# A change to a kernel

A Trainium2 kernel in Tile for eight cores. Each change is traced through the code before it is run; then its result is given, and at the end why.

## The reference

~~~python
import numpy as np
import jax
import jax.numpy as jnp
def _softmax(x, axis=-1):
    return jax.nn.softmax(x, axis=axis)
def _gelu(x):
    return jax.nn.gelu(x, approximate=True)
def _silu(x):
    return jax.nn.silu(x)
def _sigmoid(x):
    return jax.nn.sigmoid(x)
def _layernorm(x, axis=-1, eps=1e-05):
    m = jnp.mean(x, axis=axis, keepdims=True)
    v = jnp.var(x, axis=axis, keepdims=True)
    return (x - m) / jnp.sqrt(v + eps)
def _scatter_add(tgt, idx, src, axis=0):
    return tgt.at[idx].add(src)
def _segment_sum(src, seg, n):
    return jax.ops.segment_sum(src, seg, n)
kernel_name = 'mk_adj_resnorm_d2_adj_r2_e969e7'
def setup_float32(seed: int=0):
    np.random.seed(seed)
    _w = jnp.asarray
    def _rec_inputs():
        import jax
        import jax.numpy as jnp
        _gk = jax.random.key(0)
        x = -0.0002928 + 1 * jax.random.normal(jax.random.fold_in(_gk, 1), (8, 1024, 128), jnp.float32)
        _w = (1.0 + jnp.arange(1024, dtype=jnp.float32)) ** (-0.5)
        _w = _w / _w.mean()
        _pij = jnp.clip(0.00195312 * _w[:, None] * _w[None, :], 0.0, 1.0)
        _a = jax.random.uniform(jax.random.fold_in(_gk, 2), (8, 1024, 1024)) < _pij
        _af = _a.astype(jnp.float32)
        adj = _af
        return (x, adj)
    x, adj = _rec_inputs()
    def _L0_gnn_setup():
        import jax, jax.numpy as jnp
        import numpy as np
        H = 128
        EPS_RENORM = 1e-10
        EPS_LN = 1e-12
        key = jax.random.key(0)
        ks = jax.random.split(key, 10)
        B, N = (8, 1024)
        hidden_state = jax.random.normal(ks[0], (B, N, H), dtype=jnp.float32)
        adjacency_matrix = jax.random.randint(ks[1], (B, N, N), 0, 2).astype(jnp.float32)
        def lin(kw, kb):
            W = jax.random.normal(kw, (H, H), dtype=jnp.float32) * (2.0 / (H + H)) ** 0.5
            bound = 1.0 / np.sqrt(H)
            b = jax.random.uniform(kb, (H,), minval=-bound, maxval=bound, dtype=jnp.float32)
            return (W, b)
        Wl, bl = lin(ks[2], ks[3])
        Ws, bs = lin(ks[4], ks[5])
        Wr, br = lin(ks[6], ks[7])
        ln_w = jnp.ones((H,), dtype=jnp.float32)
        ln_b = jnp.zeros((H,), dtype=jnp.float32)
        return {'hidden_state': hidden_state, 'adjacency_matrix': adjacency_matrix, 'Wl': Wl, 'bl': bl, 'Ws': Ws, 'bs': bs, 'Wr': Wr, 'br': br, 'ln_w': ln_w, 'ln_b': ln_b}
    _L0_gnn_all = _L0_gnn_setup()
    _L0_gnn_in = {k: v for k, v in _L0_gnn_all.items() if k in ('Wl', 'bl', 'Ws', 'bs', 'Wr', 'br', 'ln_w', 'ln_b')}
    del _L0_gnn_all
    def _L1_gnn_setup():
        import jax, jax.numpy as jnp
        import numpy as np
        B, N, C_IN, C_OUT = (8, 1024, 128, 128)
        key = jax.random.key(0)
        k1, k2, k3 = jax.random.split(key, 3)
        x = jax.random.normal(k1, (B, N, C_IN), dtype=jnp.float32)
        adj = jax.random.uniform(k2, (B, N, N), dtype=jnp.float32)
        limit = float(np.sqrt(6.0 / (C_IN + C_OUT)))
        weight = jax.random.uniform(k3, (C_IN, C_OUT), minval=-limit, maxval=limit, dtype=jnp.float32)
        bias = jnp.zeros((C_OUT,), dtype=jnp.float32)
        return {'x': x, 'adj': adj, 'weight': weight, 'bias': bias}
    _L1_gnn_all = _L1_gnn_setup()
    _L1_gnn_in = {k: v for k, v in _L1_gnn_all.items() if k in ('weight', 'bias')}
    del _L1_gnn_all
    return {'x': x, 'adj': adj, 'L0_gnn_Wl': _L0_gnn_in['Wl'], 'L0_gnn_bl': _L0_gnn_in['bl'], 'L0_gnn_Ws': _L0_gnn_in['Ws'], 'L0_gnn_bs': _L0_gnn_in['bs'], 'L0_gnn_Wr': _L0_gnn_in['Wr'], 'L0_gnn_br': _L0_gnn_in['br'], 'L0_gnn_ln_w': _L0_gnn_in['ln_w'], 'L0_gnn_ln_b': _L0_gnn_in['ln_b'], 'L1_gnn_weight': _L1_gnn_in['weight'], 'L1_gnn_bias': _L1_gnn_in['bias']}
def reference_float32(x, adj, L0_gnn_Wl, L0_gnn_bl, L0_gnn_Ws, L0_gnn_bs, L0_gnn_Wr, L0_gnn_br, L0_gnn_ln_w, L0_gnn_ln_b, L1_gnn_weight, L1_gnn_bias):
    import jax
    import jax.numpy as jnp
    def _L0_gnn_ref(hidden_state, adjacency_matrix, Wl, bl, Ws, bs, Wr, br, ln_w, ln_b):
        import jax, jax.numpy as jnp
        import numpy as np
        H = 128
        EPS_RENORM = 1e-10
        EPS_LN = 1e-12
        B, N, Hd = hidden_state.shape
        temper = Hd ** 0.5
        u = jnp.einsum('bnh,bmh->bnm', hidden_state, hidden_state) / temper
        scores = jax.nn.softmax(u, axis=-1)
        delta = scores * adjacency_matrix
        att = delta / (jnp.sum(delta, axis=2, keepdims=True) + EPS_RENORM)
        i = jnp.arange(N)[:, None]
        j = jnp.arange(N)[None, :]
        att_left = jnp.where(j > i, att, 0.0)
        att_self = jnp.where(j == i, att, 0.0)
        att_right = jnp.where(j < i, att, 0.0)
        h_left = hidden_state @ Wl.T + bl
        h_self = hidden_state @ Ws.T + bs
        h_right = hidden_state @ Wr.T + br
        ctx = jnp.einsum('bnm,bmh->bnh', att_left, h_left) + jnp.einsum('bnm,bmh->bnh', att_self, h_self) + jnp.einsum('bnm,bmh->bnh', att_right, h_right)
        mu = jnp.mean(ctx, axis=-1, keepdims=True)
        var = jnp.mean((ctx - mu) ** 2, axis=-1, keepdims=True)
        o = ln_w * ((ctx - mu) / jnp.sqrt(var + EPS_LN)) + ln_b
        return jax.nn.relu(o)
    def _L1_gnn_ref(x, adj, weight, bias):
        import jax, jax.numpy as jnp
        import numpy as np
        B, N, C_IN, C_OUT = (8, 1024, 128, 128)
        d_inv_sqrt = (jnp.sum(adj, axis=-1) + 1e-05) ** (-0.5)
        adj_norm = d_inv_sqrt[..., :, None] * adj * d_inv_sqrt[..., None, :]
        support = jnp.einsum('bni,io->bno', x, weight)
        return jnp.einsum('bnm,bmo->bno', adj_norm, support) + bias
    x = _layernorm(x + _L0_gnn_ref(x, adj, L0_gnn_Wl, L0_gnn_bl, L0_gnn_Ws, L0_gnn_bs, L0_gnn_Wr, L0_gnn_br, L0_gnn_ln_w, L0_gnn_ln_b), axis=-1)
    x = _layernorm(x + _L1_gnn_ref(x, adj, L1_gnn_weight, L1_gnn_bias), axis=-1)
    return x
_drawn_inputs = setup_float32
def setup_float32(seed=0):
    import zlib
    import numpy as np
    out = dict(_drawn_inputs(seed))
    spreads = {'L0_gnn_ln_w': (1.0, 0.2), 'L0_gnn_ln_b': (0.0, 0.1), 'L1_gnn_bias': (0.0, 0.1)}
    factors = {'L0_gnn_bl': 3.313, 'L0_gnn_bs': 8.0}
    for name, (base, spread) in spreads.items():
        noise = np.random.default_rng([zlib.crc32(name.encode()), seed]).standard_normal(out[name].shape)
        drawn = base * np.exp(spread * noise) if base else spread * noise
        out[name] = jnp.asarray(drawn.astype(out[name].dtype))
    for name, factor in factors.items():
        out[name] = (out[name] * factor).astype(out[name].dtype)
    return out
def setup_inputs():
    return {k: jnp.asarray(v).astype(jnp.bfloat16) for k, v in setup_float32(0).items()}
def reference(**inputs):
    out = reference_float32(**{k: v.astype(jnp.float32) for k, v in inputs.items()})
    return jax.tree.map(lambda v: v.astype(jnp.bfloat16), out)
~~~

## The kernel

This version passes the check below.

~~~python
from concourse import mybir
from concourse.libnrt import PhysicalAddress, get_dma_mask_from_physical, logical_to_physical_core_id
BF = mybir.dt.bfloat16
F32 = mybir.dt.float32
I32 = mybir.dt.int32
AF = mybir.ActivationFunctionType
ALU = mybir.AluOpType
ET = mybir.EngineType
SCALE = 128.0 ** -0.5
Z_LIMIT_BITS = 0x53000000
def input_shard_spec():
    c = ("core_a", "core_b", "hbm")
    return {"x": (c, None, None), "adj": (c, None, None)}
BOOST = {
    "d1": 2.3, "Pb3": -3.8, "E20": -1.3, "Sp3": -6.2, "ep": -1.7, "Xb0": 1.1, "Xb2": -1.8, "h7":
    -5.8, "E21": -1.4, "Z3": -5.5, "res3": -3.7, "bd0": 7.3, "bd1": 6.4, "pm3": -0.5, "pm2": -4.5,
    "res0": -7.3, "bd2": 0.4, "res1": 4.4, "Z1": 1.1, "Pb1": -3.0, "deg2": -4.9, "hc4": -0.4, "rr2":
    -2.0, "Pc2": -4.2, "wt": -1.5, "ry2": 3.3, "X00": -4.1, "deg0": 4.2, "res2": -0.4, "Pb0": -3.1,
    "Xb1": -7.9, "X01": 1.9, "h2": 5.5, "Z0": -7.4, "xb2": -7.6, "xb0": 0.5, "var1": 6.2, "g51":
    0.5, "gw3": 6.8, "hc1": 6.4, "xb3": 4.3, "g31": 6.5, "g40": 3.3, "g10": 3.3, "E11": -0.9, "g41":
    -1.3, "g20": 1.2, "y2": -7.5, "g30": 0.9, "var3": -0.3, "ln1": 4.0, "Pa0": -1.3, "st1": -3.8,
    "E00": 2.8, "Sp2": 1.7, "cB0": 6.9, "xb1": 4.6, "g42": -0.4, "g73": -5.7, "had1": -0.2, "g23":
    0.5, "g43": 1.3, "tt2": -0.2, "g32": -2.0, "r20": -1.8, "X11": 3.6, "ep1": -0.4, "hc6": 3.1,
    "g50": 2.0, "r2": -1.9, "g22": 0.8, "rr": 1.6, "h5": -0.2, "r3": -0.8, "vl": -4.9, "Sp1": -1.5,
    "Pc3": 1.7, "g21": -1.0, "Pb2": -4.1, "g63": 1.0, "Pc1": -0.9, "had2": -1.1, "r21": -1.5, "hc0":
    2.3, "X21": -3.3, "g53": -1.7, "hc7": -0.1, "sq1": -7.6, "g60": 1.3, "E10": 2.0, "g01": -1.6,
    "var2": 2.6, "r23": -6.5, "o1": 1.1, "deg1": 1.0, "var0": 2.0, "cA3": -4.2, "Pa2": 3.2, "B":
    0.4, "gw": -5.0, "g12": -4.3, "gw2": -4.9, "d3": 1.9, "ry1": 1.9, "Pa1": -1.6, "rs1": 1.7,
    "rr3": 0.3, "g11": -0.7, "o2": 4.6, "g70": 5.5, "X30": 0.1, "tt1": 1.2, "h3": 0.9, "E01": 6.4,
    "g02": 1.8, "G0": 6.8, "Xb3": -5.6, "Pc0": 1.1, "o0": -0.4, "gw1": 1.2, "h0": 2.0, "zd3": 0.6,
    "cB3": -6.1, "cA1": -7.7, "st3": 3.4, "y1": 0.9, "X20": 1.7, "ln3": 0.9, "sq2": 1.9, "X31": 0.3,
    "deg3": -0.1, "zd2": -1.9, "hc5": -1.3, "Sp0": -3.0
}
class Planner:
    def __init__(self, slots):
        self.items, self.by, self.slots, self.goal = [], {}, slots, {}
    def add(self, name, eng, dur, fn, deps=(), alloc=None, free=None, at=0.0):
        self.by[name] = len(self.items)
        self.items.append((name, eng, dur, fn, tuple(deps), alloc, free, at))
    def lat(self, d, i):
        a, b = self.items[d][1], self.items[i][1]
        if a == b:
            return 0.0 if a == "PE" else 0.14
        return 0.16 if a in ("ACT", "DVE") else 0.2
    def order(self, boost=()):
        n = len(self.items)
        deps = [[self.by[d] for d in it[4]] for it in self.items]
        prio = [it[2] + self.goal.get(it[0], -6.0 if self.goal else 0.0) for it in self.items]
        for i in reversed(range(n)):
            for d in deps[i]:
                assert d < i, (self.items[i][0], self.items[d][0])
                prio[d] = max(prio[d], self.items[d][2] + self.lat(d, i) + prio[i])
        for name, v in dict(boost).items():
            if name in self.by:
                prio[self.by[name]] += v
        end, start, free_at = {}, {}, {}
        clock = {it[1]: 0.0 for it in self.items}
        slots = {k: [(0.0, i) for i in range(v)] for k, v in self.slots.items()}
        self.slot = {}
        todo, out = set(range(n)), []
        while todo:
            best = None
            for i in todo:
                name, eng, dur, fn, _, alloc, free, at = self.items[i]
                if any(d not in end for d in deps[i]):
                    continue
                if alloc and not slots[alloc]:
                    continue
                t = max([at, clock[eng]] + [end[d] + self.lat(d, i) for d in deps[i]])
                if alloc:
                    t = max(t, min(slots[alloc])[0])
                key = (t, -prio[i], i)
                if best is None or key < best[0]:
                    best = (key, i)
            assert best is not None, [self.items[i][0] for i in sorted(todo)]
            (t, _, _), i = best
            name, eng, dur, fn, _, alloc, free, at = self.items[i]
            if alloc:
                k = min(slots[alloc])
                slots[alloc].remove(k)
                self.slot[name] = k[1]
            start[i], end[i] = t, t + dur
            clock[eng] = t + dur
            if free:
                slots[self.items[self.by[free]][5]].append((t + dur + 0.18, self.slot[free]))
            todo.remove(i)
            out.append(i)
        out.sort(key=lambda i: (start[i], i))
        self.span = max([end[self.by[k]] + v for k, v in self.goal.items()] or end.values())
        self.start = {self.items[i][0]: start[i] for i in out}
        return [(self.items[i][0], self.items[i][3]) for i in out]
def kernel(tc, ins, outs):
    nc = tc.nc
    x, adj, out = ins["x"], ins["adj"], outs[0]
    with tc.sbuf_pool(name="sb", bufs=1) as pool, \
            tc.psum_pool(name="ps", bufs=1) as ps, \
            tc.manual_schedule(engines={ET.PE, ET.DVE, ET.Activation, ET.Pool, ET.SP}):
        def mm(dst, lhsT, rhs, start=False, **kw):
            nc.tensor.matmul(dst, lhsT=lhsT, rhs=rhs, start=start, stop=True, skip_group_check=True, **kw)
        xT = pool.tile([128, 1024], BF, name="xT")
        nc.sync.dma_start_transpose(out=xT[:].rearrange("p (o n) -> p o n", o=1), in_=x[0])
        w4 = pool.tile([128, 4, 128], BF, name="w4")
        cols = pool.tile([128, 4], BF, name="cols")
        lnw = pool.tile([128, 128], BF, name="lnw")
        lnb = pool.tile([128, 1], BF, name="lnb")
        lnbf = pool.tile([128, 2], F32, name="lnbf")
        xTb = pool.tile([128, 1024], F32, name="xTb")
        ip = pool.tile([128, 128], I32, name="ip")
        ic = pool.tile([128, 128], I32, name="ic")
        nc.gpsimd.iota(ip[:], pattern=[[0, 128]], base=0, channel_multiplier=1)
        nc.gpsimd.iota(ic[:], pattern=[[1, 128]], base=0, channel_multiplier=0)
        nc.sync.dma_start(out=w4[:, 0], in_=ins["L0_gnn_Wl"][:, :])
        nc.scalar.dma_start(out=w4[:, 1], in_=ins["L0_gnn_Ws"][:, :])
        nc.scalar.dma_start(out=w4[:, 2], in_=ins["L0_gnn_Wr"][:, :])
        nc.scalar.preload_act_table_set("natural_log_exp_and_others")
        for i, n in enumerate(["L0_gnn_bl", "L0_gnn_bs", "L0_gnn_br"]):
            nc.gpsimd.dma_start(out=cols[:, i:i + 1], in_=ins[n].rearrange("(p o) -> p o", o=1))
        adjq = []
        for q in range(4):
            t = pool.tile([128, 8, 256], BF, name=f"adjq{q}")
            nc.sync.dma_start_transpose(out=t[:], in_=adj[0, q * 256:(q + 1) * 256, :])
            adjq.append(t)
        nc.scalar.dma_start(out=w4[:, 3], in_=ins["L1_gnn_weight"][:, :])
        nc.gpsimd.dma_start(out=lnw[:], in_=ins["L0_gnn_ln_w"][:].partition_broadcast(128))
        nc.gpsimd.dma_start(out=lnb[:], in_=ins["L0_gnn_ln_b"].rearrange("(p o) -> p o", o=1))
        nc.gpsimd.dma_start(out=cols[:, 3:4], in_=ins["L1_gnn_bias"].rearrange("(p o) -> p o", o=1))
        ones = pool.tile([128, 256], BF, name="ones")
        jw = pool.tile([1, 1], F32, name="jw")
        eps5 = pool.tile([128, 1], F32, name="eps5")
        nc.vector.memset(ones[:], 1.0)
        nc.vector.memset(eps5[:], 1e-5)
        nc.vector.tensor_tensor(out=ip[:], in0=ip[:], in1=ic[:], op=ALU.bitwise_and)
        for s in (4, 2, 1):
            nc.vector.scalar_tensor_tensor(out=ip[:], in0=ip[:], scalar=s, in1=ip[:], op0=ALU.logical_shift_right, op1=ALU.bitwise_xor)
        nc.vector.tensor_scalar(out=ip[:], in0=ip[:], scalar1=1, scalar2=None, op0=ALU.bitwise_and)
        had_c = pool.tile([128, 128], BF, name="had_c")
        had_r = pool.tile([128, 128], BF, name="had_r")
        nc.vector.tensor_scalar(out=had_c[:], in0=ip[:], scalar1=-2.0, scalar2=1.0, op0=ALU.mult, op1=ALU.add)
        nc.vector.memset(had_c[:, 0:1], 0.0)
        cen = pool.tile([128, 128], BF, name="cen")
        ident = pool.tile([128, 128], BF, name="ident")
        perm = pool.tile([128, 2, 2, 128], BF, name="perm")
        zsel = pool.tile([128, 4, 128], BF, name="zsel")
        nc.gpsimd.memset(zsel[:], 0.0)
        for g in range(4):
            nc.gpsimd.memset(zsel[32 * g:32 * g + 32, g, 0:1], 1e-16 / 32)
        nc.gpsimd.memset(cen[:], -1.0 / 128)
        nc.gpsimd.affine_select(out=cen[:], in_=cen[:], pattern=[[-1, 128]], compare_op=ALU.not_equal, fill=127.0 / 128, base=0, channel_multiplier=1)
        nc.gpsimd.memset(ident[:], 0.0)
        nc.gpsimd.affine_select(out=ident[:], in_=ident[:], pattern=[[-1, 128]], compare_op=ALU.not_equal, fill=1.0, base=0, channel_multiplier=1)
        nc.gpsimd.memset(perm[:], 0.0)
        for jj in range(2):
            for k2 in range(2):
                nc.gpsimd.affine_select(out=perm[:, jj, k2], in_=perm[:, jj, k2], pattern=[[-2, 128]], compare_op=ALU.not_equal, fill=1.0, base=128 * jj - k2, channel_multiplier=1)
        wt = pool.tile([128, 3, 128], BF, name="wt")
        bias_h = pool.tile([128, 3, 128], F32, name="bias_h")
        bias_g = pool.tile([128, 128], F32, name="bias_g")
        cc2 = pool.tile([128, 2, 128], BF, name="cc2")
        t1 = pool.tile([128, 128], BF, name="t1")
        hc = pool.tile([128, 8, 3, 128], BF, name="hc")
        zpa = pool.tile([128, 4, 64], BF, name="zpa")
        r2 = pool.tile([128, 1], BF, name="r2")
        flag = pool.tile([1, 1], F32, name="flag")
        dsc = pool.tile([128, 2, 8], F32, name="dsc")
        degb = pool.tile([128, 8], BF, name="degb")
        deg = pool.tile([128, 8], F32, name="deg")
        epsd = pool.tile([128, 8], F32, name="epsd")
        bd = pool.tile([128, 8, 128], F32, name="bd")
        Eq = [pool.tile([128, 8, 256], BF, name=f"Eq{q}") for q in range(4)]
        Pq = [pool.tile([128, 8, 256], BF, name=f"Pq{q}") for q in range(4)]
        Sp = pool.tile([128, 8, 128], BF, name="Sp")
        Xb = pool.tile([128, 8, 128], BF, name="Xb")
        outq = [pool.tile([128, 2, 128], BF, name=f"outq{q}") for q in range(4)]
        Dg = pool.tile([128, 8, 128], BF, name="Dg")
        mx = pool.tile([128, 8], BF, name="mx")
        mxf = pool.tile([128, 8], F32, name="mxf")
        mc = pool.tile([128, 2], F32, name="mc")
        every = pool.tile([128, 4, 8, 256], BF, name="every")
        st = {}
        bank = {"E": [ps.tile([128, 4, 256], F32, name=f"E{i}") for i in range(2)],
                "M": [ps.tile([128, 512], F32, name=f"M{i}") for i in range(4)]}
        turn = {"E": 0, "M": 0}
        work = {}
        def psum(kind):
            turn[kind] += 1
            return bank[kind][(turn[kind] - 1) % len(bank[kind])]
        def wk(shape, dt, name):
            if name not in work:
                work[name] = [0] + [pool.tile(shape, dt, name=f"{name}{i}") for i in range(2)]
            work[name][0] ^= 1
            return work[name][1 + work[name][0]]
        warm = bank["M"][0]
        for i in range(12):
            nc.tensor.matmul(warm[:, 0:256], lhsT=ones[:, 0:128], rhs=ones[:], start=True, stop=True)
        nc.vector.tensor_copy(out=jw[:], in_=warm[0:1, 0:1])
        PL = Planner({"E": 2, "M": 4})
        REST = [((2, 7), (7, 8)), ((4, 8), (0, 2)), ((0, 4), (6, 8)), ((1, 6), (0, 1))]
        ADJ_AT = (14.8, 16.9, 19.0, 21.1)
        def tile_m(key):
            st[key] = psum("M")
            return st[key]
        def blk(q):
            return slice(2 * q, 2 * q + 2)
        def f_E(q, hh, shift=False):
            pe = psum("E")
            st["E", q, hh] = pe
            for ii in range(4):
                i = 4 * hh + ii
                mm(pe[:, ii], xT[:, i * 128:(i + 1) * 128], xT[:, q * 256:(q + 1) * 256], start=ii % 2 == 0)
                if shift:
                    for jj in range(2):
                        mm(pe[:, ii, jj * 128:(jj + 1) * 128], ones[:, 0:128], Dg[:, 2 * q + jj])
        def f_X(q, hh):
            nc.scalar.activation(Eq[q][:, 4 * hh:4 * hh + 4], st["E", q, hh][:], AF.Exp, scale=SCALE)
        def f_W():
            pw = tile_m("pw")
            for i in range(3):
                mm(pw[:, i * 128:(i + 1) * 128], w4[:, i], had_c[:], start=i == 0)
        def f_wt():
            nc.scalar.activation(wt[:], st["pw"][:, 0:384].rearrange("p (a b) -> p a b", a=3), AF.Copy, scale=1.0 / 128)
        def f_B():
            pb = tile_m("pb")
            for i in range(3):
                mm(pb[:, i * 128:(i + 1) * 128], cols[:, i:i + 1].to_broadcast([128, 128]), had_c[:], start=i == 0)
        def f_bias():
            nc.vector.tensor_scalar(out=bias_h[:], in0=st["pb"][:, 0:384].rearrange("p (a b) -> p a b", a=3), scalar1=1.0 / 128, scalar2=None, op0=ALU.mult)
            nc.vector.memset(bias_h[:, :, 0:1], 1e-6)
        def f_h(m):
            mm(tile_m(("h", m))[:, 0:384], xT[:, m * 128:(m + 1) * 128], wt[:], start=True)
        def f_hc(m):
            nc.vector.tensor_tensor(out=hc[:, m], in0=st["h", m][:, 0:384].rearrange("p (a b) -> p a b", a=3), in1=bias_h[:], op=ALU.add)
        def f_gw():
            pw2 = tile_m("pw2")
            mm(pw2[:, 0:128], w4[:, 3], cen[:], start=True)
            mm(pw2[:, 128:256], cols[:, 3:4].to_broadcast([128, 128]), cen[:])
        def f_gw1():
            nc.vector.tensor_copy(out=t1[:], in_=st["pw2"][:, 0:128])
            nc.vector.tensor_copy(out=bias_g[:], in_=st["pw2"][:, 128:256])
        def f_gw2():
            mm(st["pw2"][:, 256:384], t1[:], cen[:])
        def f_gw3():
            nc.vector.tensor_copy(out=cc2[:, 0], in_=st["pw2"][:, 256:384])
            nc.vector.tensor_copy(out=cc2[:, 1], in_=cen[:])
        def f_hadr():
            nc.vector.tensor_scalar(out=had_r[:], in0=ip[:], scalar1=-2.0, scalar2=1.0, op0=ALU.mult, op1=ALU.add)
            nc.vector.tensor_tensor(out=had_r[:], in0=had_r[:], in1=lnw[:], op=ALU.mult)
            nc.vector.memset(had_r[0:1, :], 0.0)
        def f_Z(q):
            cz = tile_m(("cz", q))
            for i in range(8):
                for g in range(4):
                    mm(cz[32 * g:32 * g + 32, 256:320], ones[:, 0:32], Eq[q][:, i, 64 * g:64 * g + 64], start=i == 0, tile_position=(0, 32 * g))
        def f_deg(q):
            for kk in range(2):
                for i in range(8):
                    mm(st["cz", q][:, 320 + kk:321 + kk], adjq[q][:, i, kk * 128:(kk + 1) * 128], ones[:, 0:1])
        def f_zd(q):
            nc.vector.tensor_copy(out=zpa[:, q], in_=st["cz", q][:, 256:320])
            nc.vector.tensor_copy(out=deg[:, blk(q)], in_=st["cz", q][:, 320:322])
        def f_d(q):
            lnd = wk([128, 2], F32, name="lnd")
            nc.scalar.activation(lnd[:], deg[:, blk(q)], AF.Ln, bias=eps5[:])
            nc.scalar.activation(dsc[:, 0, blk(q)], lnd[:], AF.Exp, scale=-0.5)
            nc.scalar.activation(dsc[:, 1, blk(q)], lnd[:], AF.Exp, scale=0.5)
        def f_bd(q):
            nc.gpsimd.tensor_copy(out=degb[:, blk(q)], in_=deg[:, blk(q)])
            nc.gpsimd.tensor_tensor(out=bd[:, blk(q)], in0=bias_g[:].unsqueeze(1).to_broadcast([128, 2, 128]), in1=dsc[:, 1, blk(q)].unsqueeze(2).to_broadcast([128, 2, 128]), op=ALU.mult)
        def f_P(q, eng, a, b):
            eng.tensor_tensor(out=Pq[q][:, a:b], in0=Eq[q][:, a:b], in1=adjq[q][:, a:b], op=ALU.mult)
        def f_pm(q):
            pm = wk([128, 3, 2, 128], BF, name="pm")
            st["pm", q] = pm
            dg = Pq[q][:, blk(q)].rearrange("p a (c b) -> p (a c) b", b=128)[:, 0::3]
            for s, (cm, op) in enumerate(((1, ALU.is_gt), (1, ALU.is_equal), (-1, ALU.is_gt))):
                nc.gpsimd.affine_select(out=pm[:, s], in_=dg, pattern=[[0, 2], [-cm, 128]], compare_op=op, fill=0.0, base=0, channel_multiplier=cm)
        def f_cA(q):
            cz = st["cz", q]
            for i in list(range(*REST[q][0])) + list(range(*REST[q][1])):
                mm(cz[:, 0:256], hc[:, i, 2 if i < 2 * q else 0], Pq[q][:, i])
        def f_cB(q):
            n0 = 2 * q
            cz, pm = st["cz", q], st["pm", q]
            mm(cz[:, 128:256], hc[:, n0, 2], Pq[q][:, n0, 128:256])
            mm(cz[:, 0:128], hc[:, n0 + 1, 0], Pq[q][:, n0 + 1, 0:128])
            for g in range(4):
                mm(cz[:, 64 * g:64 * g + 64], zsel[:, g], zpa[:, q])
            for s in range(3):
                for jj in range(2):
                    mm(cz[:, jj * 128:(jj + 1) * 128], hc[:, n0 + jj, s], pm[:, s, jj])
        def f_sq(q):
            st["sq", q] = wk([128, 256], BF, name="sq")
            nc.scalar.activation(st["sq", q][:], st["cz", q][:, 0:256], AF.Square)
        def f_var(q):
            mm(st["cz", q][:, 256:512], ones[:, 0:128], st["sq", q][:], start=True)
        def f_ln(q):
            st["lv", q] = wk([128, 256], F32, name="lv")
            nc.scalar.activation(st["lv", q][:], st["cz", q][:, 256:512], AF.Ln)
        def f_rs(q):
            st["rs", q] = wk([128, 256], F32, name="rs")
            nc.scalar.activation(st["rs", q][:], st["lv", q][:], AF.Exp, scale=-0.5)
        def f_tt(q):
            st["tt", q] = wk([128, 256], BF, name="tt")
            nc.vector.tensor_tensor(out=st["tt", q][:], in0=st["cz", q][:, 0:256], in1=st["rs", q][:], op=ALU.mult)
        def f_had(q):
            cz = st["cz", q]
            mm(cz[:, 0:256], had_r[:], st["tt", q][:], start=True)
        def f_y(q):
            st["y", q] = wk([128, 256], BF, name="yT")
            nc.vector.scalar_tensor_tensor(out=st["y", q][:], in0=st["cz", q][:, 0:256], scalar=lnbf[:, 1:2], in1=xTb[:, q * 256:(q + 1) * 256], op0=ALU.max, op1=ALU.add)
        def f_ry(q):
            ry = tile_m(("ry", q))
            for jj in range(2):
                mm(ry[:, 256 * jj:256 * jj + 256], st["y", q][:, jj * 128:(jj + 1) * 128], cc2[:], start=jj == 0)
        def f_st(q):
            ss = wk([128, 2], F32, name="ss")
            st["ss", q] = ss
            jk = wk([128, 128], BF, name="jk")
            for jj in range(2):
                nc.scalar.activation(jk[:], st["ry", q][:, 256 * jj + 128:256 * jj + 256], AF.Square, scale=128.0 ** -0.5, accum_out=ss[:, jj:jj + 1])
        def f_r2(q):
            st["r2", q] = wk([128, 2], F32, name="r2q")
            nc.scalar.activation(st["r2", q][:], st["ss", q][:], AF.Ln, bias=eps5[:])
            nc.scalar.activation(st["r2", q][:], st["r2", q][:], AF.Exp, scale=-0.5)
        def f_Sp(q):
            sc = wk([128, 2, 2], F32, name="sc")
            st["sc", q] = sc
            nc.vector.tensor_tensor(out=sc[:], in0=st["r2", q][:].unsqueeze(1).to_broadcast([128, 2, 2]), in1=dsc[:, :, blk(q)], op=ALU.mult)
            ry = st["ry", q][:].rearrange("p (a b) -> p a b", a=2)
            nc.vector.tensor_tensor(out=Sp[:, blk(q)], in0=ry[:, :, 0:128], in1=sc[:, 0].unsqueeze(2).to_broadcast([128, 2, 128]), op=ALU.mult)
        def f_Xb(q):
            for jj in range(2):
                nc.vector.scalar_tensor_tensor(out=Xb[:, 2 * q + jj], in0=st["ry", q][:, 256 * jj + 128:256 * jj + 256], scalar=st["sc", q][:, 1, jj:jj + 1], in1=bd[:, 2 * q + jj], op0=ALU.mult, op1=ALU.add)
        def f_G(g):
            t = psum("E")[:, 0:2].rearrange("p a b -> p (a b)") if g < 2 else tile_m(("gm", g))[:]
            st["G", g] = t[:, 0:256].rearrange("p (a b) -> p a b", a=2)
        def f_gcn(j, g):
            for k2 in range(2):
                mm(st["G", g][:, k2], adjq[g][:, j, k2::2], Sp[:, j], start=j == 0 and k2 == 0)
        def f_res(q):
            for k2 in range(2):
                for jj in range(2):
                    mm(st["G", q][64 * jj:64 * jj + 64, k2], perm[:, jj, k2, 64 * jj:64 * jj + 64], Xb[:, 2 * q + jj], tile_position=(0, 64 * jj))
        def f_lnb():
            nc.gpsimd.tensor_copy(out=lnbf[:, 0:1], in_=lnb[:])
            nc.gpsimd.tensor_scalar(out=lnbf[:, 1:2], in0=lnb[:], scalar1=-1.0, scalar2=None, op0=ALU.mult)
        def f_xb(q):
            k = slice(256 * q, 256 * q + 256)
            nc.gpsimd.tensor_scalar(out=xTb[:, k], in0=xT[:, k], scalar1=lnbf[:, 0:1], scalar2=None, op0=ALU.add)
        def f_rr():
            nc.vector.reduce_max(out=r2[:], in_=zpa[:], axis=mybir.AxisListType.XY)
        def f_rr2():
            st["pr"] = tile_m("pr")
            mm(st["pr"][0:1, 128:256], r2[:], ident[:], start=True)
        def f_rr3():
            nc.vector.reduce_max(out=flag[:], in_=st["pr"][0:1, 128:256], axis=mybir.AxisListType.X)
        def f_vl():
            st["unsafe"] = nc.values_load(flag[:].bitcast(I32), engines=[ET.PE, ET.DVE, ET.Activation, ET.Pool], min_val=0, max_val=0x7FFFFFFF)
        def f_ep():
            pd = tile_m("ep")
            for g in range(4):
                for k2 in range(2):
                    for jj in range(2):
                        mm(pd[:, 2 * g + k2:2 * g + k2 + 1], perm[:, jj, k2], degb[:, 2 * g + jj:2 * g + jj + 1], start=g + k2 + jj == 0)
        def f_ep1():
            nc.vector.tensor_scalar(out=epsd[:], in0=st["ep"][:, 0:8], scalar1=1e-5, scalar2=1e-5, op0=ALU.add, op1=ALU.mult)
        s3 = pool.tile([128, 8], F32, name="s3")
        r3 = pool.tile([128, 8], F32, name="r3")
        jkf = pool.tile([128, 128], BF, name="jkf")
        def sq_act(g):
            for k2 in range(2):
                k = 2 * g + k2
                nc.scalar.activation(jkf[:], st["G", g][:, k2], AF.Square, scale=128.0 ** -0.5, accum_out=s3[:, k:k + 1])
            for k in (2 * g, 2 * g + 1):
                nc.scalar.activation(r3[:, k:k + 1], s3[:, k:k + 1], AF.Ln, bias=epsd[:, k:k + 1])
            nc.scalar.activation(r3[:, blk(g)], r3[:, blk(g)], AF.Exp, scale=-0.5)
        def scale_out(g):
            nc.vector.tensor_tensor(out=outq[g][:], in0=st["G", g][:], in1=r3[:, blk(g)].unsqueeze(2).to_broadcast([128, 2, 128]), op=ALU.mult)
        def out_act(g):
            nc.scalar.activation(outq[g][:, 0], st["G", g][:, 0], AF.Copy, scale=r3[:, 2 * g:2 * g + 1])
        def out_dve(g):
            nc.vector.tensor_scalar(out=outq[g][:, 1], in0=st["G", g][:, 1], scalar1=r3[:, 2 * g + 1:2 * g + 2], scalar2=None, op0=ALU.mult)
        from functools import partial as F
        PE, ACT, DVE, POOL = "PE", "ACT", "DVE", "POOL"
        A = PL.add
        for q in range(4):
            for hh in range(2):
                A(f"E{q}{hh}", PE, 0.525, F(f_E, q, hh), at=11.85, alloc="E")
                A(f"X{q}{hh}", ACT, 0.9, F(f_X, q, hh), [f"E{q}{hh}"], free=f"E{q}{hh}")
        A("W", PE, 0.27, f_W, at=12.5, alloc="M")
        A("wt", ACT, 0.38, f_wt, ["W"], free="W")
        A("B", PE, 0.17, f_B, at=12.8, alloc="M")
        A("bias", DVE, 0.6, f_bias, ["B"], free="B")
        for m in range(8):
            A(f"h{m}", PE, 0.17, F(f_h, m), ["wt"], alloc="M")
            A(f"hc{m}", DVE, 0.48, F(f_hc, m), [f"h{m}", "bias"], free=f"h{m}")
        A("hadr", DVE, 0.6, f_hadr, at=15.0)
        A("gw", PE, 0.13, f_gw, at=15.0, alloc="M")
        A("gw1", DVE, 0.4, f_gw1, ["gw"])
        A("gw2", PE, 0.07, f_gw2, ["gw1"])
        A("gw3", DVE, 0.3, f_gw3, ["gw2"], free="gw")
        A("lnb", POOL, 0.26, f_lnb, at=15.0)
        for q in range(4):
            A(f"xb{q}", POOL, 0.75, F(f_xb, q), ["lnb"])
        hall = [f"hc{m}" for m in range(8)]
        for q in range(4):
            ex = [f"X{q}0", f"X{q}1"]
            at = ADJ_AT[q]
            A(f"Pa{q}", DVE, 0.34, F(f_P, q, nc.vector, 2 * q, 2 * q + 2), ex, at=at)
            (a, b), (c, d) = REST[q]
            A(f"Pb{q}", DVE, 0.07 + 0.134 * (b - a), F(f_P, q, nc.vector, a, b), ex, at=at)
            A(f"Pc{q}", POOL, 0.07 + 0.53 * (d - c), F(f_P, q, nc.gpsimd, c, d), ex, at=at)
            A(f"pm{q}", POOL, 1.06, F(f_pm, q), [f"Pa{q}"])
            A(f"Z{q}", PE, 0.36, F(f_Z, q), ex, alloc="M")
            A(f"deg{q}", PE, 0.38, F(f_deg, q), [f"Z{q}"], at=at)
            A(f"zd{q}", DVE, 0.2, F(f_zd, q), [f"deg{q}"])
            A(f"d{q}", ACT, 0.52, F(f_d, q), [f"zd{q}"])
            A(f"cA{q}", PE, 0.79, F(f_cA, q), [f"Pb{q}", f"Pc{q}", f"zd{q}"] + hall)
            A(f"cB{q}", PE, 0.66, F(f_cB, q), [f"cA{q}", f"pm{q}"])
            A(f"sq{q}", ACT, 0.26, F(f_sq, q), [f"cB{q}"])
            A(f"var{q}", PE, 0.13, F(f_var, q), [f"sq{q}"])
            A(f"ln{q}", ACT, 0.27, F(f_ln, q), [f"var{q}"])
            A(f"rs{q}", ACT, 0.31, F(f_rs, q), [f"ln{q}"])
            A(f"tt{q}", DVE, 0.35, F(f_tt, q), [f"rs{q}"])
            A(f"had{q}", PE, 0.13, F(f_had, q), [f"tt{q}", "hadr"])
            A(f"y{q}", DVE, 0.4, F(f_y, q), [f"had{q}", f"xb{q}"], free=f"Z{q}")
            A(f"ry{q}", PE, 0.26, F(f_ry, q), [f"y{q}", "gw3"], alloc="M")
            A(f"st{q}", ACT, 0.54, F(f_st, q), [f"ry{q}"])
            A(f"r2{q}", ACT, 0.43, F(f_r2, q), [f"st{q}"])
        for q in range(4):
            A(f"bd{q}", POOL, 0.7, F(f_bd, q), [f"d{q}", "gw1"])
            A(f"Sp{q}", DVE, 0.54, F(f_Sp, q), [f"r2{q}", f"d{q}"])
            A(f"Xb{q}", DVE, 0.53, F(f_Xb, q), [f"Sp{q}", f"bd{q}"], free=f"ry{q}")
        A("ep", PE, 0.38, f_ep, [f"bd{q}" for q in range(4)], alloc="M")
        A("ep1", DVE, 0.08, f_ep1, ["ep"], free="ep")
        A("rr", DVE, 0.34, f_rr, [f"zd{q}" for q in range(4)])
        A("rr2", PE, 0.08, f_rr2, ["rr"], alloc="M")
        A("rr3", DVE, 0.2, f_rr3, ["rr2"], free="rr2")
        A("vl", DVE, 0.4, f_vl, ["rr3"])
        for g in range(4):
            A(f"G{g}", PE, 0.0, F(f_G, g), ["X30", "X31"] if g < 2 else ["ry3", "ep", "rr2", "cA3"], alloc="E" if g < 2 else "M")
            for j in range(8):
                A(f"g{j}{g}", PE, 0.132, F(f_gcn, j, g), [f"G{g}", f"Sp{j // 2}", f"zd{g}"] + ([f"g0{g}"] if j else []))
            A(f"res{g}", PE, 0.14, F(f_res, g), [f"Xb{g}", f"g0{g}"])
        for g in range(4):
            gg = [f"g{j}{g}" for j in range(8)] + [f"res{g}", "ep1", "vl"]
            A(f"r{g}", ACT, 1.15, F(sq_act, g), gg)
            if g == 3:
                A(f"o{g}a", ACT, 0.26, F(out_act, g), [f"r{g}"])
                A(f"o{g}d", DVE, 0.2, F(out_dve, g), [f"r{g}"])
            else:
                A(f"o{g}", DVE, 0.36, F(scale_out, g), [f"r{g}"])
        for g in range(4):
            PL.goal[f"o{g}" if g < 3 else f"o{g}a"] = -1.25 * g
        order = PL.order(BOOST)
        cut = [n for n, _ in order].index("vl") + 1
        def emit(items):
            for name, fn in items:
                if name in PL.slot:
                    turn[PL.items[PL.by[name]][5]] = PL.slot[name]
                fn()
        emit(order[:cut])
        with tc.If(st["unsafe"] <= Z_LIMIT_BITS, preferred_fallthrough_block=True) as safe:
            emit(order[cut:])
        with safe.Else():
            for k in range(8):
                for c in range(2):
                    pu = psum("M")
                    mm(pu[:], xT[:, k * 128:(k + 1) * 128], xT[:, c * 512:(c + 1) * 512], start=True)
                    nc.vector.reduce_max(out=mc[:, c:c + 1], in_=pu[:], axis=mybir.AxisListType.X)
                nc.vector.reduce_max(out=mx[:, k:k + 1], in_=mc[:], axis=mybir.AxisListType.X)
                nc.vector.tensor_copy(out=mxf[:, k:k + 1], in_=mx[:, k:k + 1])
                nc.vector.tensor_scalar(out=Dg[:, k], in0=ident[:], scalar1=mxf[:, k:k + 1], scalar2=-1.0, op0=ALU.mult, op1=ALU.mult)
            f_gw()
            f_gw1()
            f_gw2()
            f_gw3()
            f_hadr()
            f_W()
            f_wt()
            f_B()
            f_bias()
            f_lnb()
            for m in range(8):
                f_h(m)
                f_hc(m)
            for q in range(4):
                for hh in range(2):
                    f_E(q, hh, True)
                    f_X(q, hh)
                f_Z(q)
                f_deg(q)
                f_zd(q)
                f_d(q)
                f_bd(q)
                f_xb(q)
                f_P(q, nc.vector, 2 * q, 2 * q + 2)
                f_P(q, nc.vector, *REST[q][0])
                f_P(q, nc.gpsimd, *REST[q][1])
                for f in (f_pm, f_cA, f_cB, f_sq, f_var, f_ln, f_rs, f_tt, f_had, f_y, f_ry, f_st, f_r2, f_Sp, f_Xb):
                    f(q)
            f_ep()
            f_ep1()
            for g in range(4):
                f_G(g)
                for j in range(8):
                    f_gcn(j, g)
                f_res(g)
                sq_act(g)
                scale_out(g)
        groups = [(0, 1, 4), (0, 4, 6), (0, 6, 8), (1, 1, 4), (1, 4, 8), (2, 1, 8), (3, 1, 8)]
        with tc.collective(replica_groups=[list(range(8))], shared_outs=[every[:]], sems=len(groups)) as cc:
            for arm in tc.SwitchCoreId([ET.Pool, ET.SP], n=256):
                rank = arm.logical % 8
                if rank:
                    tgt = logical_to_physical_core_id(arm.logical - rank, arm.node_id_4, trn_type="TRN2")
                    pa = PhysicalAddress.from_phys(tgt)
                    mask = get_dma_mask_from_physical(arm.pa.phys, tgt)
                    for (g, lo, hi), sem in zip(groups, cc.sems):
                        if lo <= rank < hi:
                            cc.remote_dma(every[:, g, rank], outq[g][:].rearrange("p a b -> p (a b)"), remote_sem=sem, pid=pa.pnc, routing_id=pa.rid, dma_engine_mask=mask)
                else:
                    cc.wait_entry_barrier(synchronizes=[])
                    done = set()
                    for (g, lo, hi), sem in zip(groups, cc.sems):
                        rows = slice(g * 256, (g + 1) * 256)
                        if g not in done:
                            nc.sync.dma_start(out=out[0, rows, :].rearrange("(p a) f -> p (a f)", a=2), in_=outq[g][:].rearrange("p a b -> p (a b)"))
                            done.add(g)
                        cc.wait_inc(sem, sum(16 if r < 4 else 8 for r in range(lo, hi)), acquire=[every[:, g, lo:hi]])
                        nc.sync.dma_start(out=out[lo:hi, rows, :].rearrange("r (p a) f -> p r (a f)", a=2), in_=every[:, g, lo:hi])
~~~

## The check

Each version is built for the chip and then run in the instruction-level simulator with its race detector on. The run must end, and the outputs must be finite and agree with the reference within bounds. A version can fail by a data race, a semaphore race, a deadlock, NaN or inf, wrong values, a read of memory that it has not written, or a refusal by the build. The simulator fills memory that was never written with NaN and refuses most reads of bytes that still belong to an earlier tile. Tile gives a tile its slot at its first write; tiles of one tag take their slots in the order in which the code first writes them, while other ready work may be reordered; a deadlock over slots is found when the kernel is built.

## Change 1, to the kernel above

~~~diff
--- before.py
+++ after.py
@@ -12,24 +12,22 @@
     c = ("core_a", "core_b", "hbm")
     return {"x": (c, None, None), "adj": (c, None, None)}
 BOOST = {
-    "d1": 2.3, "Pb3": -3.8, "E20": -1.3, "Sp3": -6.2, "ep": -1.7, "Xb0": 1.1, "Xb2": -1.8, "h7":
-    -5.8, "E21": -1.4, "Z3": -5.5, "res3": -3.7, "bd0": 7.3, "bd1": 6.4, "pm3": -0.5, "pm2": -4.5,
-    "res0": -7.3, "bd2": 0.4, "res1": 4.4, "Z1": 1.1, "Pb1": -3.0, "deg2": -4.9, "hc4": -0.4, "rr2":
-    -2.0, "Pc2": -4.2, "wt": -1.5, "ry2": 3.3, "X00": -4.1, "deg0": 4.2, "res2": -0.4, "Pb0": -3.1,
-    "Xb1": -7.9, "X01": 1.9, "h2": 5.5, "Z0": -7.4, "xb2": -7.6, "xb0": 0.5, "var1": 6.2, "g51":
-    0.5, "gw3": 6.8, "hc1": 6.4, "xb3": 4.3, "g31": 6.5, "g40": 3.3, "g10": 3.3, "E11": -0.9, "g41":
-    -1.3, "g20": 1.2, "y2": -7.5, "g30": 0.9, "var3": -0.3, "ln1": 4.0, "Pa0": -1.3, "st1": -3.8,
-    "E00": 2.8, "Sp2": 1.7, "cB0": 6.9, "xb1": 4.6, "g42": -0.4, "g73": -5.7, "had1": -0.2, "g23":
-    0.5, "g43": 1.3, "tt2": -0.2, "g32": -2.0, "r20": -1.8, "X11": 3.6, "ep1": -0.4, "hc6": 3.1,
-    "g50": 2.0, "r2": -1.9, "g22": 0.8, "rr": 1.6, "h5": -0.2, "r3": -0.8, "vl": -4.9, "Sp1": -1.5,
-    "Pc3": 1.7, "g21": -1.0, "Pb2": -4.1, "g63": 1.0, "Pc1": -0.9, "had2": -1.1, "r21": -1.5, "hc0":
-    2.3, "X21": -3.3, "g53": -1.7, "hc7": -0.1, "sq1": -7.6, "g60": 1.3, "E10": 2.0, "g01": -1.6,
-    "var2": 2.6, "r23": -6.5, "o1": 1.1, "deg1": 1.0, "var0": 2.0, "cA3": -4.2, "Pa2": 3.2, "B":
-    0.4, "gw": -5.0, "g12": -4.3, "gw2": -4.9, "d3": 1.9, "ry1": 1.9, "Pa1": -1.6, "rs1": 1.7,
-    "rr3": 0.3, "g11": -0.7, "o2": 4.6, "g70": 5.5, "X30": 0.1, "tt1": 1.2, "h3": 0.9, "E01": 6.4,
-    "g02": 1.8, "G0": 6.8, "Xb3": -5.6, "Pc0": 1.1, "o0": -0.4, "gw1": 1.2, "h0": 2.0, "zd3": 0.6,
-    "cB3": -6.1, "cA1": -7.7, "st3": 3.4, "y1": 0.9, "X20": 1.7, "ln3": 0.9, "sq2": 1.9, "X31": 0.3,
-    "deg3": -0.1, "zd2": -1.9, "hc5": -1.3, "Sp0": -3.0
+    "d1": 1.7, "Pb3": 0.8, "Sp3": 1.7, "ep": -7.0, "Xb0": 4.8, "h7": 2.0, "E21": 0.7, "res3": -0.8,
+    "bd0": -0.1, "pm2": -1.0, "res0": -1.7, "Z1": 0.6, "Pb1": -1.1, "wt": 6.4, "ry2": 5.0, "X00":
+    0.4, "res2": 7.2, "Pb0": -7.2, "Xb1": -5.8, "xb2": -1.6, "var1": -0.8, "xb3": 1.6, "g40": 0.5,
+    "g10": -0.3, "E11": -4.5, "g41": 1.9, "y2": -1.1, "var3": 1.2, "ln1": -6.3, "Pa0": -1.9, "st1":
+    -0.3, "E00": 3.0, "Sp2": -3.3, "g42": 7.9, "g73": 0.5, "had1": -1.9, "g23": -0.4, "g43": -7.7,
+    "tt2": -0.4, "g32": 2.9, "r20": 7.6, "X11": -0.1, "ep1": -1.5, "g50": 2.0, "r2": 7.5, "h5": 1.8,
+    "Pc3": 0.3, "Pb2": 0.1, "Pc1": -1.2, "had2": -0.1, "r21": 1.8, "hc0": 1.1, "X21": -3.1, "g53":
+    -1.1, "g60": 0.2, "g01": 1.2, "var2": 1.7, "r23": 0.1, "deg1": 2.8, "var0": -1.7, "cA3": 7.9,
+    "Pa2": -4.0, "g12": 1.2, "gw2": 5.2, "d3": 1.3, "rs1": -1.2, "rr3": 5.2, "g11": 0.9, "o2": 7.4,
+    "E01": 4.0, "g02": 1.2, "Pc0": 7.4, "h0": -0.9, "zd3": 0.9, "cB3": -2.0, "cA1": -5.9, "st3":
+    -1.2, "y1": 1.7, "ln3": 0.3, "sq2": 0.7, "X31": -4.6, "deg3": -5.8, "hadr": -4.4, "g13": 1.6,
+    "hc3": 0.3, "G2": -4.2, "bd3": -4.1, "y0": -0.1, "g00": -1.2, "ry0": 0.4, "y3": -1.0, "hc2":
+    -2.0, "X10": 4.5, "d0": -6.1, "Z2": -1.2, "pm1": -1.7, "G1": 0.2, "sq3": -1.5, "ry3": -1.2,
+    "h6": 2.0, "lnb": 5.8, "g62": 0.2, "cB2": 1.8, "g71": -1.3, "cB1": 1.3, "tt3": 4.0, "g72": 0.5,
+    "cA2": -1.6, "o3a": 5.9, "tt0": -6.3, "o3d": 1.2, "d2": -0.3, "pm0": 3.5, "h4": 4.2, "rs3":
+    -6.4, "g03": 1.3, "E30": -7.4
 }
 class Planner:
     def __init__(self, slots):
~~~

### Trace

1. The diff has one hunk, the `BOOST` dictionary. It drops names such as `"cB0"`, `"vl"`, `"Z0"`, `"gw"` and `"hc4"`, adds names such as `"pm0"`, `"tt0"`, `"E30"` and `"hadr"`, and alters nearly all the rest. No tile, shape, pool, semaphore or instruction body is edited. What moves is the order returned by `PL.order(BOOST)`, and with it the `PL.slot` banks, the `cut` at `vl`, and the alternation of the `wk` buffers.

2. What a boost does: `prio[self.by[name]] += v` comes after the propagation loop, and the key is `(t, -prio[i], i)`. A boost therefore only breaks ties between items with the same earliest start. Dependencies in `deps` still hold, because an item with `d not in end` is skipped. The final sort is by `(start[i], i)`. Only `G` has zero duration, and its index is below that of its users, so it stays ahead of them.

3. Could the planner run out of slots, so that `assert best is not None` fires? `E` has 2 slots, each freed by its `X`; `G0` and `G1` wait for `X30` and `X31`. `M` has 4. The bad case is four `Z` holding every slot while an `h` still needs one. `Z3` needs both `X3` items, and the E order traced below puts `X30` last, long after all `h` items and `gw` have their slots. `G2` and `G3` wait for `"ry3", "ep", "rr2", "cA3"`, which leaves two slots for any remaining `ry`. No block is found.

4. PSUM bits: does a new order let one `start=True` clear another group? In a `cz` bank, `Z` precedes `deg`, `zd`, `cA`, `cB`, `sq` and `var` by listed dependencies. In a `G` bank every `g{j}{g}` carries `[f"g0{g}"] if j` and `res` carries `g0{g}`, so the clearing matmul is first. The Trainium skill's PSUM page says `first_mm` clears the whole bank in the written quadrants. The later groups here start only after the earlier sums are finished or read, or rely on that clear. This closes.

5. The cut: `vl` has lost its -4.9 and may move earlier. Each `r{g}` lists `"vl"`, so no square or output precedes it. The `Else` arm rebuilds `gw`, `hadr`, `W`, `B`, `lnb`, `h` and every q stage from loaded inputs and constants made before the plan, so any cut is enough for it. With self scores near 11 to 16, the sums of exponentials lie far below the 2^39 in `Z_LIMIT_BITS`; the safe arm runs.

6. The unguarded matter is `wk`. `work[name][0] ^= 1` gives two buffers in call order, and the planner has no edge from a buffer's reader to its third writer. If three `f_pm` calls are emitted before the first `f_cB`, the first mask set is overwritten. Tile would order the accesses, so the result would be wrong values, not a race. Does `"Pb0": -7.2` hold `cA0` and `cB0` back that far?

7. Early plan. `E01` starts at 11.85 and `E00` at 12.375. `W` runs at 12.9 and `B` at 13.17. `wt` (+6.4) beats `X00` at 13.475. `E21` (+0.7) takes the slot at 13.655, then come `E10`, `E20`, `E31`, `E11`, `E30`. The h order is 4, 6, 7, 5; `Z0` is at 15.46; then h1, h2, h3, with `deg0` at 17.38 and h0 at 17.76.

8. DVE: hc4 14.55, hc6 15.03, hc5 15.51, hc7 15.99, hc1 16.47, `Pa0` 16.95 (it beats hc2), hc3 17.29, hc2 17.77, hc0 18.25, `zd0` 18.73 to 18.93. At 18.93 `Pb2` cannot start before 19.0. `gw` went after `Z2` on PE, 18.815 to 18.945, so `gw1` is ready only at 19.145. The tie is `Pb0` (-7.2 on a high base) against `hadr` (-4.4 on a lower one). `Pb0` wins and ends near 19.67. The feared delay does not occur.

9. Then `Z1` and `deg1` go ahead of `cA0`, which runs about 20.59 to 21.38, and `cB0` starts near 21.38. `pm0` was done by about 19.2. DVE goes on with `Pb2`, `Pa1` to 20.62, `zd2`, `zd1`, `Pb1` to about 21.63, `Pb3`, `Pa3` to 22.71, `gw1`, and `Pa2` to about 23.45. POOL runs `Pc2`, `Pc1`, `Pc3`, `pm1` near 22.1, `pm3` near 23.15. The third mask write is thus about 1.8 after `cB0`.

10. The fourth writer, `pm2` near 24.2, reuses the buffer of `pm1`. Is `cB1` emitted before it? `cA1` has -5.9, and PE takes `cA2` at 22.04 and `var0` at 22.83 first. `cA1` then runs 22.96 to 23.75 and `cB1` starts near 23.75. That is ahead by about 0.4, which hand rounding does not make comfortable.

11. Other pairs: `sq` to `var`, `ln` to `rs`, `st` to `r2`. Each reader follows its writer by one short step, while third writers wait for a third q chain, over a microsecond later. `rs` to `tt` with `"tt0": -6.3` has the slack of two whole q chains, as DVE thins out after 25. `Sp` to `Xb` with `"Xb1": -5.8` needs `Xb1` before `Sp3`, which sits at the end of the `ry3` chain with idle DVE time before it.

12. The collective tail reads only `outq` and `every`, and its `groups` and counts are untouched; both arms fill `outq`.

13. Weighing: the riskiest access is the fourth `wk` mask write against `cB1`. The traced starts (23.75 against 24.2) keep it in order, though no dependency does. Everything else is closed by `deps` or by step 4. The forecast is a pass; if it fails, the likely form is wrong values from a reused mask buffer.

Verdict before the run: it passes the check (chance of passing: 66 in 100).

### Result

The version gave wrong values.

~~~text
AssertionError: relative error 2.174103e-01 > 2e-2
assert 0.21741026907302666 < 0.02
~~~

## Trying a fix

The message says only that the output is off by 0.217 against 2e-2. Recounting the plan, DVE runs Sp0 (about 29.7), Sp1 (31.5), rr3, Sp2 (32.2), vl and Xb2 up to about 33.7. By then both Sp3 and Xb1 are ready. `"Sp3": 1.7`, once -6.2, lifts Sp3 to about 4.4; `"Xb1": -5.8` leaves Xb1 at about -4.4, so Sp3 goes first. Its `wk(..., name="sc")` is the fourth call and returns the buffer of Sp1. Xb1 then scales quarter 1's residual with quarter 3's factors. Step 11 took the opposite order. `deps` has no edge from a buffer's reader to its next writer. Each `wk` name is drawn once per quarter in the plan, so four buffers remove the reuse for `sc`, `pm` and the others, with the new boosts kept.

~~~diff
--- before.py
+++ after.py
@@ -185,6 +185,6 @@
         def wk(shape, dt, name):
             if name not in work:
-                work[name] = [0] + [pool.tile(shape, dt, name=f"{name}{i}") for i in range(2)]
-            work[name][0] ^= 1
+                work[name] = [0] + [pool.tile(shape, dt, name=f"{name}{i}") for i in range(4)]
+            work[name][0] = (work[name][0] + 1) % 4
             return work[name][1 + work[name][0]]
         warm = bank["M"][0]
~~~

Each quarter of the plan now has its own `sc`, `pm`, `r2q` and other work buffers, so no emission order can overwrite one before its reader. The plan itself does not change. The two added copies of each name cost roughly 12 KiB per partition, beside about 105 KiB already held, below the limit. Some buffers are first written inside an arm, as `outq` already is. The remaining risk is an error elsewhere in the hand recount; every other listed dependency was found covered. Chance of passing: 91 in 100.

The patched version passed the check.

The run confirms that reuse inside `wk` was the fault, since only its buffers changed. It does not single out `sc`: the pair `Sp3`, `Xb1` rests on the hand recount, and all names got four tiles at once. The patch cures by storage and adds no order. It gives up some SBUF space and keeps every new boost. Counted from the shapes, the added copies take about 10.8 KiB per partition, beside about 109 KiB held before, so both figures given before the run were rough. The patched version was not run on a chip.

## Why change 1 failed

The rule comes from the code: `work[name][0] ^= 1` hands out two tiles in the order in which the planner emits the calls, and `st[..., q]` keeps only a reference to one. A tile is therefore safe only if its last reader is emitted before the second later call under the same name. Nothing in `Planner` demands that where the reader is another item. Tile keeps the accesses in the order in which they are emitted, so no race appears, only finite wrong values.

The same lines stood in the first kernel, where nothing but the order that the old `BOOST` gave kept a reader in a later item ahead of the reuse. Only `lnd` and `jk` are written and last used inside one call. A chip would be harmed too, because the program itself carries the wrong order of writes.

The trace in hindsight. Step 6 found the mechanism and foresaw wrong values, but then followed one buffer, the masks. Step 10 kept `cB1` ahead of `pm2` on a margin that it itself called not comfortable. The recount behind the try blames another name, which the trace never timed.

Step 11 closed the other names without working them out. It put `Xb1` before `Sp3` on "idle DVE time before it", yet no start for any `Sp` or `Xb` was given. An item that is ready still waits while higher priorities are ready with it. By the recount, `"Xb1": -5.8` therefore mattered where DVE was busy with `rr3`, `Sp2`, `vl` and `Xb2`. The pairs `f_tt` to `f_had`, `f_y` to `f_ry` and `f_r2` to `f_Sp` are missing from its list altogether. So "Everything else is closed by `deps` or by step 4" in step 13 is false: `deps` contains no reuse edge for any `wk` name.

The planner is deterministic and printed with every duration, so running `order` to the end for each `wk` name would have shown any inverted pair.

To carry over. When a change alters only scheduling priorities, check for each rotating buffer that the plan has an edge, or a chain of edges, from the last reader to the call that reuses the tile. Where there is none, give each use its own tile, or trace every such pair in the new order exactly and do not close on a rounded margin.
